# A change to a kernel

A Trainium2 kernel in raw Bass. Each change is traced through the code before it is run; then its result is given, and at the end why.

## The inputs

From the reference program:

~~~python
kernel_name = 'mk_adj_preln_d4_adj_r2_af1c97'
~~~

The reference program's inputs, by name, type and shape:

~~~text
x: float32 [1354, 256]
adj: float32 [1354, 1354]
L0_gnn_weight: float32 [256, 256]
L0_gnn_learnable_diag_1: float32 [256]
L0_gnn_bias: float32 [256]
L1_gnn_W_sa: float32 [256, 256]
L1_gnn_a_sa: float32 [1, 512]
L1_gnn_W_gcnb: float32 [256, 256]
L1_gnn_b_gcnb: float32 [256]
L1_gnn_Wa: float32 [1, 512]
L1_gnn_ba: float32 [1]
L1_gnn_Wb: float32 [1, 512]
L1_gnn_bb: float32 [1]
L2_gnn_W_stack: float32 [2, 256, 512]
L3_gnn_W1: float32 [256, 64]
L3_gnn_W2: float32 [64, 64]
L3_gnn_W3: float32 [256, 64]
L3_gnn_U1: float32 [2, 256, 256]
L3_gnn_U2: float32 [2, 256, 256]
L3_gnn_U3: float32 [2, 256, 256]
L3_gnn_gamma: float32 [256]
L3_gnn_beta: float32 [256]
~~~

## The kernel

This version passes the check below. Parts that the changes do not touch are left out, as marked.

~~~python
from contextlib import ExitStack
import concourse.bass as bass
from concourse import mybir
F32 = mybir.dt.float32
F32R = mybir.dt.float32r
U32 = mybir.dt.uint32
ALU = mybir.AluOpType
ACT = mybir.ActivationFunctionType
AX = mybir.AxisListType
P = 128
N = 1354
NT = -(-N // P)
NP = NT * P
D = 256
KB = D // P
BANK = 512
CHUNKS = [(c, min(BANK, N - c)) for c in range(0, N, BANK)]
LN_EPS = 1e-5
SLOPE = 0.01
P_NUC = 0.9
RT = 4
PIECES = [(0, 4), (4, 8), (8, NT)]
BASE_BITS = 0x38000000
TOP_BIT = 26
SEARCH_BITS = 27
# ... lines 26 to 31 stand in the diff
GA = {name: NT * k for k, name in enumerate(["L0", "L1b", "L1a", "L2a", "L2b", "A0", "A1"])}
STR = {name: NT * k for k, name in enumerate(["L2a", "L2b", "A0", "A1"])}
GAL1A = [GA["L1b"] + 2 * t + 2 for t in range(NT)]
GAL1B = [GA["L1b"] + 2 * t + 1 for t in range(NT)]
SCO = {name: NT * k for k, name in enumerate(["L2a", "L2b", "A0", "A1"])}
MSK = {name: NT * k for k, name in enumerate(["L1a", "L2a", "L2b"])}
KEEP = {name: NT * k for k, name in enumerate(["A0", "A1"])}
WPREP = {name: k + 1 for k, name in enumerate(["L0", "L1", "L1r", "L2a", "L2b", "L3q", "L3a"])}
NORM = {name: k + 1 for k, name in enumerate(["L0", "L1", "L2", "L3", "end"])}
def wait(eng, sem, value):
    if isinstance(value, int) and value <= 0:
        return
    eng.wait_ge(sem, value)
def pipeline(eng, *steps, peel=3, first=0, ring=2):
    def turn(t, place, static):
        for lag, step in steps:
            if static and not 0 <= t - lag < NT:
                continue
            step(t - lag, (place - lag) % ring)
    for t in range(first, peel):
        turn(t, t % ring, True)
    if peel < NT:
        assert (NT - peel) % ring == 0
        with eng.Fori(peel, NT - ring + 1, ring) as t:
            for k in range(ring):
                turn(t + k, (peel + k) % ring, False)
    for t in range(NT, NT + max(lag for lag, _ in steps)):
        turn(t, t % ring, True)
# ... lines 60 to 67 left out
def build(nc, x, adjT, w0, d0, b0, w_sa, a_sa, w_gc, b_gc, wa, ba, wb, bb, w_l2, w1, w2, w3, u1, u2, u3, gamma,
          beta, out):
    with ExitStack() as ctx:
        def sb(name, shape, dt=F32, at=ctx):
            return at.enter_context(nc.sbuf_tensor(name, shape, dt))
        def sem(name):
            return ctx.enter_context(nc.semaphore(name))
# ... lines 75 to 82 left out
        FH = sb("feat_hi", [P, NT, D + 2], F32R)
        FL = sb("feat_lo", [P, NT, D + 2], F32R)
        sb("feat_rest", [P, 16])
        with ExitStack() as whole:
            L1S = sb("e_strip", [P, 2, NP], F32, whole)
# ... lines 88 to 91 left out
        SL = sb("strip_lo_buf", [P, 2, NT, P], F32R)
        TMP = sb("tmp", [P, NP])
        with ExitStack() as whole:
            UW = sb("u_weights", [P, KB, 4 * D], F32, whole)
        WH = sb("w_hi_buf", [P, KB, 520], F32R)
        WL = sb("w_lo_buf", [P, KB, 520], F32R)
        W12 = sb("w12", [P, KB, 64])
        ident = sb("ident", [P, P])
        onezero = sb("onezero", [P, NT, 2])
        ticks = sb("ticks", [P, 48])
        bcast = sb("bcast", [P, D])
        stats = sb("stats", [P, NT, 6])
        mv = sb("mean_var", [P, NT, 2])
        var = sb("var_eps", [P, NT])
# ... lines 106 to 117 stand in the diff
        flags = sb("flags", [P, 3])
        real = sb("real_row", [P, 1])
        flag_i = sb("flag_int", [1, 3], U32)
        vab = sb("vab", [P, NT, 3])
        tab = sb("tab", [P, NT, 2])
        bab = sb("bab", [P, 2])
        d1 = sb("d1", [P, KB])
        hT_H = SH[:, 0, 0:KB * RT, :].rearrange("p (k r) i -> p k r i", k=KB)
        hT_L = SL[:, 0, 0:KB * RT, :].rearrange("p (k r) i -> p k r i", k=KB)
        rows_in = TMP[:, 0:RT * D].rearrange("p (r d) -> p r d", r=RT)
        raw = TMP[:, 0:KB * 520].rearrange("p (k n) -> p k n", k=KB)
        strip = TMP[:, :].rearrange("p (j i) -> p j i", j=NT)
        expt = [Y[:, :, :].rearrange("p t d -> p (t d)")[:, b * NP:(b + 1) * NP] for b in range(2)]
        l1_strip = [*expt, L1S[:, 1, :]]
# ... lines 132 to 148 left out
        with ExitStack() as scope:
            E = sb("e_rows", [P, NT, N], F32, scope)
# ... lines 151 to 153 left out
            with ExitStack() as s5:
                EQ = sb("is_tie", [P, NT, N], mybir.dt.uint8, s5)
# ... lines 156 to 165 left out
        tie_row = [L1S[:, b, 0:N] for b in range(2)]
        kept_t = [TMP[:, :], ET2[:, :]]
# ... lines 168 to 174 left out
        ld_x = [sem(f"ld_x_{k}") for k in range(len(PIECES))]
        ld_adj, ld_small, ld_l1, ld_w, ld_late, stored = (sem(n) for n in (
            "ld_adj", "ld_small", "ld_l1", "ld_w", "ld_late", "stored"))
        consts = sem("consts")
        raw_ready = sem("raw_ready")
        w_hi, w_lo = sem("w_hi"), sem("w_lo")
        w12_t, w12_c, w12_m, w12_d = (sem(n) for n in ("w12_t", "w12_c", "w12_m", "w12_d"))
        var_ready, std_ready, norm_ready = sem("var_ready"), sem("std_ready"), sem("norm_ready")
        h_rows = sem("h_made")
        staged = sem("rows_staged")
        turned = sem("rows_turned")
        turn_hi, turn_lo = sem("turn_hi"), sem("turn_lo")
        projected = sem("projected")
        proj_hi, proj_read = sem("proj_hi"), sem("proj_read")
        strip_hi, strip_lo = sem("strip_hi"), sem("strip_lo")
        gathered, gather_read = sem("gathered"), sem("gather_read")
        q_staged, scored, maxed, exped = (sem(n) for n in ("q_staged", "scored", "maxed", "exped"))
        strip_turned, masked, kept = sem("strip_turned"), sem("masked"), sem("kept")
        z_summed, scored_z, e_raw = sem("z_summed"), sem("lrelu_made"), sem("e_raw")
        gate_in, gate_out = sem("gate_in"), sem("gate_out")
        sig_out, x_l1 = sem("sig_out"), sem("x_l1")
        ld_u, ld_strip = sem("ld_u"), [sem(f"ld_strip_{b}") for b in range(2)]
        s_gathered, s_scaled, y_from_h = sem("s_gathered"), sem("s_scaled"), sem("y_from_h")
        t_gathered, t_scaled, t_turned, t_copied, t_product, t_done, flag_read = (sem(n) for n in (
            "t_gathered", "t_scaled", "t_turned", "t_copied", "t_product", "t_done", "flag_read"))
        cand_ready, act_step = sem("cand_ready"), sem("act_step")
        flag_ready, flag_sum = sem("flag_ready"), sem("flag_sum")
# ... lines 202 to 207 stand in the diff
        fin, x_beta = sem("final_rows"), sem("x_plus_beta")
        dve_mid, dve_tail, dve_seq = (sem(n) for n in ("dve_mid", "dve_tail", "dve_seq"))
        fin_a = sem("final_scaled")
        block = ctx.enter_context(nc.Block())
        def w_rows(w):
            return w.rearrange("(k p) n -> p k n", p=P)
        def jrows(tile):
            return tile[:, 0:NP].rearrange("p (j i) -> p j i", j=NT)
        def turned_bank(b):
            return TP[:, BANK * b:BANK * b + D].rearrange("p (k i) -> p k i", k=KB)
        def turned_width(t, r):
            if r % 2:
                return t * P - P, 2 * P
            if isinstance(t, int) and t == NT - 1:
# ... lines 222 to 234 left out
        def cols(t):
            return bass.ds(t * P, P)
        @block.sync
        def _(sp):
# ... lines 239 to 286 left out
            sp.wait_ge(strip_turned, SCO["A0"] + NT)
# ... lines 288 to 292 left out
            for k, (t0, t1) in enumerate(PIECES):
                sp.wait_ge(fin, k + 1)
                full = min(t1, N // P)
                sp.dma_start(out[t0 * P:full * P, :].rearrange("(t p) d -> p t d", p=P),
                             Y[:, t0:full, :]).then_inc(stored, 16)
            sp.dma_start(out[full * P:N, :], Y[0:N - full * P, full, :]).then_inc(stored, 16)
# ... lines 299 to 305 left out
        def _(pool):
# ... lines 307 to 314 left out
            pool.affine_select(out=real[:, :], in_=onezero[:, 0, 1:2], compare_op=ALU.is_ge, fill=1.0,
                               base=-(N - (NT - 1) * P), pattern=[[0, 1]], channel_multiplier=1).then_inc(consts, 1)
            def stage_q(s0, kb, src_hi, src_lo, dst_hi, dst_lo):
                def step(t, b):
                    wait(pool, scored, s0 + t - 1)
                    pool.tensor_copy(dst_hi(b), src_hi[:, 0:kb, cols(t)])
                    pool.tensor_copy(dst_lo(b), src_lo[:, 0:kb, cols(t)]).then_inc(q_staged, 1)
# ... lines 322 to 326 left out
            for name in ("L2a", "L2b"):
                pool.wait_ge(proj_read, PJ[name] + NT)
                pool.wait_ge(proj_hi, PJ[name] + NT)
                pipeline(pool, (0, q_l2(SCO[name])))
            for name, pj in (("A0", "L3q"), ("A1", "L3a")):
                pool.wait_ge(proj_read, PJ[pj] + NT)
                pool.wait_ge(proj_hi, PJ[pj] + NT)
                pipeline(pool, (0, q_a(SCO[name])))
                if name == "A0":
# ... lines 336 to 338 left out
                    pool.tensor_tensor(X[:, :, :], X[:, :, :], bet[:, :].rearrange("p (a d) -> p a d", a=1).broadcast_to(
                        [P, NT, D]), ALU.add).then_inc(x_beta, 1)
        @block.scalar
        def _(act):
# ... lines 343 to 349 left out
            def stage_norm(p0):
                def step(t, r):
                    wait(act, turned, p0 + t - 3)
                    act.activation(rows_in[:, r:r + 1, :], X[:, bass.ds(t, 1), :], ACT.Relu,
                                   bias=nmr[:, bass.ds(t, 1)], scale=rstd[:, bass.ds(t, 1)]).then_inc(staged, 1)
                return step
            def stage_copy(p0, src):
                def step(t, r):
                    wait(act, turned, p0 + t - 3)
                    act.activation(rows_in[:, r:r + 1, :], src[:, bass.ds(t, 1), :], ACT.Copy).then_inc(staged, 1)
                return step
            def turn(p0):
                def step(t, r):
                    wait(act, turned, p0 + t + 1)
                    wait(act, projected, p0 + t - 2 - r % 2)
                    act.activation(hT_H[:, :, r, :], turned_bank(r % 2), ACT.Copy).then_inc(turn_hi, 1)
                return step
            def evac(p0, *parts):
                def step(t, r):
                    wait(act, projected, p0 + t + 1)
                    ins = None
                    for part in parts:
                        done = part(t, r)
                        ins = ins if done is None else done
                    ins.then_inc(proj_hi, 1)
                return step
            def project_rows(p0, stage, *parts, peel=7, before=()):
                pipeline(act, (2, turn(p0)), (0, stage), *before, (4, evac(p0, *parts)), peel=peel, ring=RT)
# ... lines 378 to 383 left out
            def copy_part(dst, bank, c0, n, scale=None):
                def part(t, r):
                    b = r % 2
                    if scale is None:
                        return act.activation(dst(t), pbank[b][bank][:, c0:c0 + n], ACT.Copy)
                    return act.activation(dst(t), pbank[b][bank][:, c0:c0 + n], ACT.Copy,
                                          scale=scale[:, bass.ds(t, 1)])
                return part
            def hi_of_tmp(name, src):
                def step(t, b):
                    wait(act, masked, MSK[name] + t + 1)
                    wait(act, gathered, GA[name] + t - 1)
                    act.activation(SH[:, b, :, :], jrows(src[b]), ACT.Copy).then_inc(strip_hi, 1)
                return step
            def exp_l2(s0):
                def step(t, b):
                    wait(act, maxed, s0 + t + 1)
                    wait(act, strip_turned, s0 + t - 1)
                    act.activation(expt[b][:, 0:N], SC[:, 0:N], ACT.Exp, bias=nmax[:, bass.ds(t, 1)],
                                   accum_out=zsum[:, bass.ds(t, 1)]).then_inc(exped, 1)
# ... lines 404 to 409 left out
            project_rows(PJ["L0"], stage_norm(PJ["L0"]), copy_part(lambda t: F1[:, bass.ds(t, 1), 0:D], 0, D, D))
# ... lines 411 to 418 left out
            project_rows(
                PJ["L1"], stage_norm(PJ["L1"]), copy_part(lambda t: F1[:, bass.ds(t, 1), 0:D + 2], 0, 0, D + 2),
# ... lines 421 to 423 left out
            def z_l1(t):
# ... lines 425 to 427 left out
                for j in range(NT):
                    ins = act.activation(z[:, j, :], SLB[:, cols(t)], ACT.Identity, bias=vab[:, j, 2:3])
                ins.then_inc(z_summed, 1)
            def exp_l1(t):
                act.wait_ge(scored_z, t + 1)
                act.activation(l1_strip[t % 3], l1_strip[t % 3], ACT.Exp, scale=-1.0).then_inc(e_raw, 1)
            def gate_l1(t):
                act.wait_ge(gate_in, t + 1)
                act.activation(tab[:, t, :], tab[:, t, :], ACT.Exp, scale=-1.0).then_inc(gate_out, 1)
# ... lines 437 to 450 left out
            def norm_h(t, r=0):
                act.activation(H[:, bass.ds(t, 1), :], X[:, bass.ds(t, 1), :], ACT.Relu, bias=nmr[:, bass.ds(t, 1)],
                               scale=rstd[:, bass.ds(t, 1)]).then_inc(h_rows, 1)
            for name in ("L2a", "L2b"):
# ... lines 455 to 459 left out
                project_rows(
                    PJ[name], stage_norm(PJ[name]) if name == "L2a" else stage_copy(PJ[name], H), copy_part(lambda t: FH[:, bass.ds(t, 1), 0:D], 0, 0, D),
                    turned_part(lambda c, n: TH[:, :, bass.ds(c, n)], 2),
# ... lines 463 to 465 left out
                pipeline(act, (0, exp_l2(SCO[name])), (1, hi_of_tmp(name, [TMP, TMP])))
# ... lines 467 to 471 left out
            project_rows(
                PJ["L3q"], stage_norm(PJ["L3q"]), lambda t, r: act.activation(relu_sum[:, bass.ds(t, 1)], var[:, bass.ds(t, 1)], ACT.Copy),
                turned_part(lambda c, n: TQH[:, :, bass.ds(c, n)], 1), before=[(1, norm_h)])
            def exp_a(s0):
                def step(t, b):
                    wait(act, maxed, s0 + t + 1)
                    act.activation(E[:, bass.ds(t, 1), :], [SC, TP][b][:, 0:N], ACT.Exp, bias=nmax[:, bass.ds(t, 1)],
                                   accum_out=zsum[:, bass.ds(t, 1)]).then_inc(exped, 1)
                return step
            def coarse(name):
                out2 = UA[:, :, :].rearrange("p t d -> p (t d)")
                before = COARSE_BITS["A0"] if name == "A1" else 0
                with act.Fori(0, COARSE_BITS[name], 1) as i:
                    act.wait_ge(cand_ready, i + (before + 1))
                    for k in range(2 * ACT_TILES):
                        t = DVE_TILES + k // 2
                        if k >= 2:
                            act.wait_ge(act_step, i * (2 * ACT_TILES) + (before * 2 * ACT_TILES + k - 1))
                        act.activation(out2[:, (k % 2) * N:(k % 2 + 1) * N], E[:, t, :],
                                       [ACT.Relu, ACT.Sign][k % 2], bias=nudged[:, t:t + 1],
                                       accum_out=[relu_sum, sign_sum][k % 2][:, t:t + 1]).then_inc(act_step, 1)
            def strip_of_turned(name):
                def step(t, b):
                    wait(act, strip_turned, SCO[name] + t + 1)
# ... lines 496 to 501 stand in the diff
                act.activation(FG[:, t, D:2 * D], s_half(t), ACT.Copy, scale=rcol[:, t:t + 1]).then_inc(s_scaled, 1)
            def scale_t(t):
                act.wait_ge(t_gathered, t + 1)
                if t >= 2:
                    act.wait_ge(t_turned, t - 1)
                act.activation(UR[:, t % 2, 0:D], t_bank(t)[:, 0:D], ACT.Copy, scale=rrow[:, t:t + 1])
                act.activation(UR[:, t % 2, D:2 * D], t_bank(t)[:, D:2 * D], ACT.Copy,
                               scale=rcol[:, t:t + 1]).then_inc(t_scaled, 1)
            def copy_t(t):
                act.wait_ge(t_turned, t + 1)
                if t >= 2:
                    act.wait_ge(t_product, t - 1)
                for b in range(2):
                    ins = act.activation(UT[:, t % 2, 2 * KB * b:2 * KB * (b + 1), :],
                                         OUT[b][:, :].rearrange("p (k i) -> p k i", k=2 * KB), ACT.Copy)
                ins.then_inc(t_copied, 1)
            def out_t(t):
                act.wait_ge(t_product, t + 1)
                act.activation(Y[:, t, :], t_z, ACT.Copy).then_inc(t_done, 1)
            def finish_t(t0, t1):
                scale_t(t0)
                for t in range(t0, t1):
                    if t + 1 < t1:
                        scale_t(t + 1)
                    copy_t(t)
                    out_t(t)
            pipeline(act, (0, exp_a(SCO["A0"])))
            coarse("A0")
            for t in range(NT):
# ... lines 531 to 537 stand in the diff
            project_rows(
                PJ["L3a"], stage_copy(PJ["L3a"], UA), copy_part(lambda t: H[:, bass.ds(t, 1), :], 0, D, D),
                turned_part(lambda c, n: TQH[:, :, bass.ds(c, n)], 1))
            pipeline(act, (0, exp_a(SCO["A1"])))
# ... lines 542 to 548 stand in the diff
            def last(t):
                act.activation(Y[:, bass.ds(t, 1), :], Y[:, bass.ds(t, 1), :], ACT.Identity,
                               bias=nmr[:, bass.ds(t, 1)], scale=rstd[:, bass.ds(t, 1)]).then_inc(fin_a, 1)
            each_tile(act, last)
        @block.tensor
        def _(pe):
            def turn(p0):
                def step(t, r):
                    b = r % 2
                    wait(pe, staged, p0 + t + 1)
                    wait(pe, turn_hi, p0 + t - 1)
                    wait(pe, turn_lo, p0 + t - 1)
                    for k in range(KB):
                        ins = pe.transpose(TP[:, BANK * b + k * P:BANK * b + (k + 1) * P],
                                           rows_in[:, r, k * P:(k + 1) * P], ident[:, :])
                    ins.then_inc(turned, 1)
# ... lines 565 to 588 left out
                def step(t, r):
                    wait(pe, turn_lo, p0 + t + 1)
                    wait(pe, turn_hi, p0 + t + 1)
                    body(t, r).then_inc(projected, 1)
# ... lines 593 to 600 left out
            def project_rows(p0, body, peel=7):
                pipeline(pe, (1, turn(p0)), (3, project(p0, body)), peel=peel, ring=RT)
            def gather(name, *groups):
                def step(t, b):
                    wait(pe, strip_hi, STR[name] + t + 1)
                    wait(pe, strip_lo, STR[name] + t + 1)
                    wait(pe, gather_read, GA[name] + t - 1)
                    for c0, fh, fl, n in groups:
                        for m, (left, right) in enumerate([(SH, fh), (SL, fh), (SH, fl)]):
                            for j in range(NT):
                                ins = pe.matmul(OUT[b][:, c0:c0 + n], left[:, b, j, :], right[:, j, 0:n],
                                                start=(m == 0 and j == 0), stop=(m == 2 and j == NT - 1))
                    ins.then_inc(gathered, 1)
# ... lines 614 to 635 left out
                def step(t, b):
                    wait(pe, strip_hi, STR[name] + t + 1)
                    wait(pe, gather_read, GA[name] + t - 1)
                    for j in range(NT):
                        ins = pe.matmul(OUT[b][:, 0:D], ADJ[:, b, j, :], H[:, j, :], start=(j == 0), stop=(j == NT - 1))
                    ins.then_inc(gathered, 1)
                return step
            def scores_l2(s0):
                def step(t, b):
                    wait(pe, q_staged, s0 + t + 1)
                    wait(pe, exped, s0 + t)
                    for c, n in CHUNKS:
                        for m, (q, k2) in enumerate([(QH, TH), (QL, TH), (QH, TL)]):
                            for k in range(KB):
                                ins = pe.matmul(SC[:, c:c + n], q[:, b, k, :], k2[:, KB + k, c:c + n],
                                                start=(m == 0 and k == 0), stop=(m == 2 and k == KB - 1))
                    ins.then_inc(scored, 1)
                return step
            def turn_l2(s0, m0):
                def step(t, b):
                    wait(pe, exped, s0 + t + 1)
                    wait(pe, masked, m0 + t)
                    for j in range(NT):
                        ins = pe.transpose(TP[:, j * P:(j + 1) * P], expt[b][:, j * P:(j + 1) * P], ident[:, :])
                    ins.then_inc(strip_turned, 1)
                return step
            def scores_a(s0):
                def step(t, b):
                    wait(pe, q_staged, s0 + t + 1)
                    wait(pe, exped, s0 + t - 1)
                    for c, n in CHUNKS:
                        for m, (q, k2) in enumerate([(AQH, TQH), (AQL, TQH), (AQH, TQL)]):
                            ins = pe.matmul([SC, TP][b][:, c:c + n], q[:, b, :], k2[:, 1, c:c + n], start=(m == 0),
                                            stop=(m == 2))
                    ins.then_inc(scored, 1)
                return step
            def turn_a(name):
                def step(t, b):
                    wait(pe, kept, KEEP[name] + t + 1)
                    wait(pe, strip_hi, STR[name] + t - 1)
                    for j in range(NT):
                        ins = pe.transpose(turned_a[b][:, j, :], kept_t[b][:, j * P:(j + 1) * P], ident[:, :])
                    ins.then_inc(strip_turned, 1)
                return step
            one = (0, FH, FL, D)
# ... lines 681 to 689 left out
            pipeline(pe, (0, gather_l0), peel=NT)
# ... lines 691 to 721 left out
            for name in ("L2a", "L2b"):
# ... lines 723 to 726 left out
                if name != "L2a":
                    pe.wait_ge(exped, SCO[name])
# ... lines 729 to 731 left out
                pipeline(pe, (0, scores_l2(SCO[name])), (1, turn_l2(SCO[name], MSK[name])), (2, gather(name, one)))
# ... lines 733 to 761 left out
            def raised(name, k):
                pe.wait_ge(flag_ready, 2 * (name == "A1") + k + 1)
                pe.matmul(flag_out[:, k:k + 1], onezero[:, 0, 0:1], flags[:, k:k + 1], start=True,
                          stop=True).then_inc(flag_sum, 1)
                pe.wait_ge(flag_read, 2 * (name == "A1") + k + 1)
# ... lines 767 to 776 left out
            for name, pj in (("A0", "L3q"), ("A1", "L3a")):
                pe.wait_ge(proj_read, PJ[pj] + NT)
                pe.wait_ge(proj_hi, PJ[pj] + NT)
                pipeline(pe, (0, scores_a(SCO[name])))
                pe.wait_ge(exped, SCO[name] + NT)
                if name == "A0":
# ... lines 783 to 813 left out
                pipeline(pe, (0, turn_a(name)), (1, gather_whole(name)))
                if name == "A0":
                    pe.wait_ge(w_lo, WPREP["L3a"])
                    pe.wait_ge(gather_read, GA["A0"] + NT)
                    project_rows(PJ["L3a"], proj_l3a)
        @block.vector
        def _(dve):
# ... lines 821 to 833 left out
            def stat(t, src):
                return dve.bn_stats(stats[:, bass.ds(t, 1), :], src[:, bass.ds(t, 1), :])
            def norm_stats(name):
# ... lines 837 to 839 left out
                dve.tensor_scalar(var[:, :], mv[:, :, 1], LN_EPS, None, ALU.add).then_inc(var_ready, 1)
                dve.wait_ge(std_ready, NORM[name])
                then(dve.reciprocal(rstd[:, :], std[:, :]))
                dve.scalar_tensor_tensor(out=nmr[:, :], in0=mv[:, :, 0], scalar=-1.0, in1=rstd[:, :], op0=ALU.mult,
                                         op1=ALU.mult).then_inc(norm_ready, 1)
# ... lines 845 to 848 left out
                def step(t, r):
                    wait(dve, turn_hi, p0 + t + 1)
                    wait(dve, projected, p0 + t - 2 - r % 2)
                    dve.tensor_tensor(hT_L[:, :, r, :], turned_bank(r % 2), hT_H[:, :, r, :].bitcast(F32),
                                      ALU.subtract).then_inc(turn_lo, 1)
# ... lines 854 to 861 left out
                def step(t, r):
                    wait(dve, projected, p0 + t + 1)
                    wait(dve, proj_hi, p0 + t + 1)
                    body(t, r).then_inc(proj_read, 1)
                return step
            def project_rows(p0, body, peel=7):
                pipeline(dve, (2, turn(p0)), (4, evac(p0, body)), peel=peel, ring=RT)
            def lo_of_turned(t, r, dst_lo, dst_hi, banks):
                ins = None
                for c, n, src, which in turned_products(t, r, banks):
                    ins = lo(dst_lo[:, which, bass.ds(c, n)], src, dst_hi[:, which, bass.ds(c, n)])
# ... lines 873 to 876 left out
                def step(t, b):
                    wait(dve, gathered, g0 + t + 1)
                    body(t, b).then_inc(gather_read, 1)
                return step
            one = lambda a, t: a[:, bass.ds(t, 1)]
            row = lambda a, t, n=D: a[:, bass.ds(t, 1), 0:n]
# ... lines 883 to 888 left out
            then(dve.tensor_scalar(d1[:, :], d1[:, :], 1.0, None, ALU.add))
            dve.wait_ge(ld_w, LD["L0"])
            for k in range(KB):
                ins = dve.tensor_scalar(raw[:, k, D:2 * D], raw[:, k, 0:D], d1[:, k:k + 1], None, ALU.mult)
# ... lines 893 to 896 left out
            def evac_l0(t, r):
                b = r % 2
                link0(t, 1, dve.tensor_tensor(row(X, t), row(X, t), pbank[b][0][:, 0:D], ALU.add))
                return dve.tensor_tensor(row(X, t), row(X, t), bcast[:, :], ALU.add)
# ... lines 901 to 904 left out
            for k in range(KB):
                for side in range(2):
                    then(dve.tensor_tensor_reduce(out=junk[:, :], in0=raw[:, k, D + 6:D + 6 + D],
                                                  in1=abc[:, side * D:(side + 1) * D], scale=1.0, scalar=0.0,
                                                  op0=ALU.mult, op1=ALU.add, accum_out=wlr[:, k, side:side + 1]))
# ... lines 910 to 917 left out
            def sum_column(t, b):
                dve.tensor_reduce(one(colsum, t), AT[:, bass.ds(t, 1), :], AX.X, ALU.add).then_inc(col_sums, 1)
            dve.wait_ge(ld_adj, 16 * NT)
            pipeline(dve, (0, sum_column), (0, read(GA["L0"], read_l0)))
# ... lines 922 to 924 left out
            then(dve.tensor_scalar(colsum, colsum, 1.0, 1e-12, ALU.add, ALU.max))
            then(dve.reciprocal(rcol, colsum))
            def evac_l1(t, r):
                b = r % 2
                dve.tensor_copy(row(F2, t), pbank[b][1][:, 0:D])
                return dve.tensor_copy(vab[:, bass.ds(t, 1), :], pbank[b][0][:, D + 2:D + 5])
# ... lines 931 to 937 left out
            for c in range(2):
                ins = dve.tensor_scalar(vab[:, :, c:c + 1], vab[:, :, c:c + 1], bab[:, c:c + 1], None, ALU.add)
            then(ins)
            def lrelu_l1(t):
                dve.wait_ge(z_summed, t + 1)
                z = l1_strip[t % 3]
                dve.scalar_tensor_tensor(out=z, in0=z, scalar=SLOPE, in1=z, op0=ALU.mult,
                                         op1=ALU.max).then_inc(scored_z, 1)
            def mask_l1(t):
                dve.wait_ge(e_raw, t + 1)
                e = jrows(l1_strip[t % 3])
                dve.scalar_tensor_tensor(out=e, in0=AT[:, :, cols(t)], scalar=0.0, in1=e, op0=ALU.not_equal,
                                         op1=ALU.mult).then_inc(masked, 1)
            def read_l1b(t):
                dve.wait_ge(gathered, GAL1B[t])
                dve.tensor_tensor(tab[:, t, :], OUT[0][:, D:D + 2], vab[:, t, 0:2], ALU.add).then_inc(gate_in, 1)
                dve.tensor_copy(rowsum[:, t:t + 1], OUT[0][:, D + 2:D + 3])
                dve.tensor_tensor(U1B[:, t, :], OUT[0][:, 0:D], bgc[:, :], ALU.add).then_inc(gather_read, 1)
            link_t = chain(dve_tail, 5)
            def read_l1a(t):
                dve.wait_ge(gate_out, t + 1)
                dve.tensor_scalar(tab[:, t, :], tab[:, t, :], 1.0, None, ALU.add).then_inc(dve_tail, 1)
                dve.wait_ge(gathered, GAL1A[t])
                link_t(t, 2, dve.tensor_scalar(den[:, t:t + 1], OUT[1][:, D:D + 1], 1e-5, None, ALU.add))
                dve.tensor_tensor(den[:, t:t + 1], den[:, t:t + 1], tab[:, t, 0:1], ALU.mult).then_inc(dve_tail, 1)
                link_t(t, 4, dve.reciprocal(tab[:, t, 1:2], tab[:, t, 1:2]))
                dve.reciprocal(ra[:, t:t + 1], den[:, t:t + 1])
                link_t(t, 5, dve.tensor_scalar(U1B[:, t, :], U1B[:, t, :], tab[:, t, 1:2], None, ALU.mult))
                dve.scalar_tensor_tensor(out=U1B[:, t, :], in0=OUT[1][:, 0:D], scalar=ra[:, t:t + 1],
                                         in1=U1B[:, t, :], op0=ALU.mult, op1=ALU.add).then_inc(gather_read, 1)
            def add_piece(k):
                t0, t1 = PIECES[k]
                dve.wait_ge(sig_out, k + 1)
                then(dve.tensor_tensor(X[:, t0:t1, :], X[:, t0:t1, :], U1B[:, t0:t1, :], ALU.add))
# ... lines 972 to 990 left out
            then(dve.tensor_scalar(rowsum, rowsum, 1.0, 1e-12, ALU.add, ALU.max))
            then(dve.reciprocal(rrow, rowsum))
            norm_stats("L2")
            for b in range(2):
                ins = dve.memset(expt[b][:, N:NP], 0.0)
            ins.then_inc(pads, 1)
            mark(x_l1)
            for name in ("L2a", "L2b"):
# ... lines 999 to 1009 left out
                def top(t, b):
                    wait(dve, scored, SCO[name] + t + 1)
                    dve.tensor_reduce(one(nmax, t), SC[:, 0:N], AX.X, ALU.max, negate=True).then_inc(maxed, 1)
                def mask(t, b):
                    wait(dve, strip_turned, SCO[name] + t + 1)
                    wait(dve, strip_hi, STR[name] + t)
                    wait(dve, strip_lo, STR[name] + t)
                    dve.tensor_tensor(strip, TPS, AT[:, :, cols(t)], ALU.mult).then_inc(masked, 1)
# ... lines 1018 to 1022 left out
                def read_l2(t, b):
                    wait(dve, exped, SCO[name] + t + 1)
                    link2(t, 1, dve.reciprocal(one(rz, t), one(zsum, t)))
                    link2(t, 2, dve.scalar_tensor_tensor(out=vrow[:, :], in0=OUT[b][:, 0:D], scalar=one(rz, t),
                                                         in1=row(H, t), op0=ALU.mult, op1=ALU.add))
                    ins = dve.scalar_tensor_tensor(out=row(H, t), in0=vrow[:, :], scalar=SLOPE, in1=vrow[:, :],
                                                   op0=ALU.mult, op1=ALU.max)
                    if last:
                        link2(t, 3, ins)
                        link2(t, 4, dve.tensor_tensor(row(X, t), row(X, t), row(H, t), ALU.add))
                        ins = stat(t, X)
                    return ins
                pipeline(dve, (0, top), (1, mask), (1, lo_masked), (2, read(GA[name], read_l2)))
# ... lines 1036 to 1042 left out
            def evac_l3q(t, r):
                both = lo_of_turned(t, r, TQL, TQH, 1)
                return dve.memset(one(mass, t), 0.0) if both is None else both
            project_rows(PJ["L3q"], evac_l3q)
            dve.wait_ge(consts, 7)
            for name in ("A0", "A1"):
                def top_a(t, b):
                    wait(dve, scored, SCO[name] + t + 1)
                    dve.tensor_reduce(one(nmax, t), [SC, TP][b][:, 0:N], AX.X, ALU.max, negate=True).then_inc(maxed, 1)
                pipeline(dve, (0, top_a))
                dve.wait_ge(exped, SCO[name] + NT)
                n = int(name == "A1")
                dve.tensor_scalar(target, zsum, P_NUC, None, ALU.mult)
                for kt in kept_t:
                    ins = dve.memset(kt[:, N:NP], 0.0)
                then(ins)
                def search(s, turns, base, own):
# ... lines 1060 to 1063 left out
                    def search_turn(i):
# ... lines 1065 to 1073 left out
                        if own < NT:
                            dve.tensor_scalar(nudged, cand, -(1.0 - 2.0 ** -20), None,
                                              ALU.mult).then_inc(cand_ready, 1)
                        first = done[0]
                        for t in range(own):
                            if t >= 2:
                                reached(first + t - 1)
                            last = counted(dve.scalar_tensor_tensor(
                                out=kept_t[t % 2][:, 0:N], in0=E[:, t, :], scalar=cand[:, t:t + 1], in1=E[:, t, :],
                                op0=ALU.is_ge, op1=ALU.mult, accum_out=mass[:, t:t + 1]))
                        counted(dve.tensor_single_scalar(bits.bitcast(U32), bits.bitcast(U32), 1,
                                                         ALU.logical_shift_right))
                        if own < NT:
                            dve.wait_ge(act_step, i * (2 * ACT_TILES) + ((n * COARSE_BITS["A0"] + 1) * 2 * ACT_TILES))
                            reached(counted(dve.scalar_tensor_tensor(
                                out=acc[:, own:], in0=sign_sum[:, own:], scalar=float(N), in1=nudged[:, own:],
                                op0=ALU.add, op1=ALU.mult)))
                            last = counted(dve.scalar_tensor_tensor(
                                out=mass[:, own:], in0=acc[:, own:], scalar=-0.5, in1=relu_sum[:, own:],
                                op0=ALU.mult, op1=ALU.add))
                        reached(last)
                        reached(counted(dve.tensor_tensor(keep, mass, target, ALU.is_ge)))
                        reached(counted(dve.tensor_tensor(cand, cand, keep, ALU.mult)))
# ... lines 1097 to 1105 left out
                then(dve.tensor_single_scalar(upper.bitcast(U32), cut.bitcast(U32),
                                              (1 << (TOP_BIT + 1 - COARSE_BITS[name])) - 1, ALU.bitwise_or))
                then(dve.tensor_scalar(upper, upper, 1.0 + 2.0 ** -23, None, ALU.mult))
# ... lines 1109 to 1115 left out
                def look_below(s, base):
                    def below_upper(t):
                        if t >= 2:
                            dve.wait_ge(s, base + 2 * t - 1)
                        dve.scalar_tensor_tensor(out=kept_t[t % 2][:, 0:N], in0=E[:, t, :], scalar=upper[:, t:t + 1],
                                                 in1=E[:, t, :], op0=ALU.is_lt, op1=ALU.mult,
                                                 accum_out=below[:, t:t + 1]).then_inc(s, 1)
                    below_upper(0)
                    for t in range(NT):
# ... lines 1125 to 1127 left out
                        dve.max(t8[:, t, :], kept_t[t % 2][:, 0:N]).then_inc(s, 1)
# ... lines 1129 to 1134 left out
                    next_step(dve.tensor_tensor(in9[:, :, 0], zsum, below, ALU.subtract))
                    next_step(dve.tensor_tensor_scan(flat9(sum9), flat9(same_tile), flat9(in9), 0.0, ALU.mult, ALU.add))
                    next_step(dve.tensor_tensor(m8, sum9[:, :, 0:8], wide(target, 8), ALU.is_ge))
                    dve.tensor_reduce(over, m8, AX.X, ALU.add).then_inc(s, 1)
                    next_step(dve.scalar_tensor_tensor(out=y8, in0=m8, scalar=4.0, in1=t8, op0=ALU.mult, op1=ALU.add),
                              2)
                    next_step(dve.tensor_reduce(acc, y8, AX.X, ALU.min))
                    next_step(dve.tensor_tensor(upper, upper, acc, ALU.min))
                    next_step(dve.tensor_tensor(m8, t8, wide(upper, 8), ALU.is_ge))
                    dve.tensor_reduce(acc, m8, AX.X, ALU.add).then_inc(s, 1)
                    next_step(dve.tensor_tensor(short, m8[:, :, 7], over, ALU.add), 2)
                    next_step(dve.tensor_tensor(acc, acc, short, ALU.add))
                    next_step(dve.tensor_single_scalar(short, acc, 8.0, ALU.is_gt))
                    next_step(dve.tensor_tensor(over, in9[:, :, 0], target, ALU.is_ge))
                    return done[0]
                def mass_above(s, base, dst):
                    dve.tensor_tensor(m8, t8, wide(upper, 8), ALU.is_gt).then_inc(s, 1)
                    dve.wait_ge(s, base + 1)
                    dve.tensor_tensor(m8, m8, t8, ALU.mult).then_inc(s, 1)
                    dve.wait_ge(s, base + 2)
                    dve.tensor_reduce(dst, m8, AX.X, ALU.add).then_inc(s, 1)
                    dve.wait_ge(s, base + 3)
                    dve.tensor_tensor(dst, dst, in9[:, :, 0], ALU.add).then_inc(s, 1)
                    dve.wait_ge(s, base + 4)
                    return base + 4
                def raised_flag(k, flag, done):
                    done(dve.tensor_tensor(flag[:, NT - 1:], flag[:, NT - 1:], real[:, :], ALU.mult))
# ... lines 1162 to 1170 left out
                then(dve.tensor_tensor(open_, short, over, ALU.max))
                unsettled = raised_flag(0, open_, then)
                def settle_ties():
                    m = second_look[name]
                    m1 = mass_above(m, 0, strict)
                    m2 = look_below(m, m1)
                    m3 = mass_above(m, m2, above)
                    m4 = m3 + 5
                    for k, ins in enumerate([
                            lambda: dve.tensor_tensor(strict, strict, above, ALU.subtract),
                            lambda: dve.tensor_tensor(strict, strict, over, ALU.mult),
                            lambda: dve.tensor_tensor(strict, strict, above, ALU.add),
                            lambda: dve.tensor_tensor(tied, short, over, ALU.max),
                            lambda: dve.tensor_tensor(tied, tied, open_, ALU.mult)], 1):
                        ins().then_inc(m, 1)
                        dve.wait_ge(m, m3 + k)
                    for t in range(NT):
                        dve.tensor_scalar(EQ[:, t, :], E[:, t, :], upper[:, t:t + 1], 0.0, ALU.is_equal, ALU.add,
                                          accum_out=ties[:, t:t + 1]).then_inc(m, 1)
                    dve.wait_ge(m, m4 + NT)
                    m5 = m4 + NT
                    for k, (dst, left, right, op) in enumerate([
                            (acc, upper, ties, ALU.mult), (acc, acc, strict, ALU.add), (acc, acc, target, ALU.is_lt),
                            (bad, strict, target, ALU.is_ge), (bad, bad, acc, ALU.max), (bad, bad, tied, ALU.mult)], 1):
# ... lines 1195 to 1197 left out
                    def step(ins):
                        m6[0] += 1
                        ins.then_inc(m, 1)
                        dve.wait_ge(m, m6[0])
                    any_bad = raised_flag(1, bad, step)
                    with dve.If(any_bad >= 1):
                        g = general[name]
                        b1 = search(g, SEARCH_BITS, 0, NT)
                        for t in range(NT):
                            if t >= 2:
                                dve.wait_ge(g, b1 + t - 1)
                            dve.scalar_tensor_tensor(out=kept_t[t % 2][:, 0:N], in0=E[:, t, :], scalar=cut[:, t:t + 1],
                                                     in1=E[:, t, :], op0=ALU.is_gt, op1=ALU.mult,
                                                     accum_out=strict[:, t:t + 1]).then_inc(g, 1)
                        for t in range(NT):
                            dve.tensor_scalar(EQ[:, t, :], E[:, t, :], cut[:, t:t + 1], None,
                                              ALU.is_equal).then_inc(g, 1)
                        dve.tensor_copy(upper, cut).then_inc(g, 1)
                        dve.memset(tied, 1.0).then_inc(g, 1)
                        dve.wait_ge(g, b1 + 2 * NT + 2)
                    s = tie_step[name]
                    dve.reciprocal(acc, upper).then_inc(s, 1)
                    dve.tensor_tensor(qlim, target, strict, ALU.subtract).then_inc(s, 1)
                    dve.tensor_scalar(tied, tied, -2.0 * N, 2.0 * N + 1.0, ALU.mult, ALU.add).then_inc(s, 1)
                    dve.wait_ge(s, 3)
                    dve.tensor_tensor(qlim, qlim, acc, ALU.mult).then_inc(s, 1)
                    dve.wait_ge(s, 4)
                    dve.tensor_tensor(qlim, qlim, tied, ALU.add).then_inc(s, 1)
                    dve.wait_ge(s, 5)
                def drop_ties(t):
# ... lines 1228 to 1240 stand in the diff
                                             in1=E[:, bass.ds(t, 1), :], op0=ALU.is_ge, op1=ALU.mult,
                                             accum_out=one(zkept, t)).then_inc(kept, 1)
                link_a = chain(dve_tail, 1)
                link_y = chain(dve_mid, 1) if name == "A1" else None
                def read_a(t, b):
                    wait(dve, kept, KEEP[name] + t + 1)
                    link_a(t, 1, dve.reciprocal(one(rkept, t), one(zkept, t)))
                    if name == "A0":
                        return dve.tensor_scalar(row(UA, t), OUT[b][:, 0:D], one(rkept, t), None, ALU.mult)
                    link_y(t, 1, dve.scalar_tensor_tensor(out=row(Y, t), in0=OUT[b][:, 0:D], scalar=one(rkept, t),
                                                          in1=row(Y, t), op0=ALU.mult, op1=ALU.add))
# ... lines 1252 to 1265 stand in the diff
                if name == "A0":
                    dve.wait_ge(y_from_h, 1)
                    dve.wait_ge(ld_w, LD["L3a"])
                    mark(raw_ready)
                    split_w("L3a", WL[:, :, 0:2 * D], raw[:, :, 0:2 * D], WH[:, :, 0:2 * D])
                    def evac_l3a(t, r):
                        b = r % 2
                        lo_of_turned(t, r, TQL, TQH, 1)
                        return dve.tensor_tensor(row(Y, t), row(Y, t), pbank[b][0][:, 0:D], ALU.add)
                    project_rows(PJ["L3a"], evac_l3a)
            norm_stats("end")
            dve.wait_ge(ld_late, 32)
            dve.wait_ge(x_beta, 1)
            for t0, t1 in PIECES:
                dve.wait_ge(fin_a, t1)
                then(dve.tensor_tensor(Y[:, t0:t1, :], Y[:, t0:t1, :],
                                       gam[:, :].rearrange("p (a d) -> p a d", a=1).broadcast_to([P, t1 - t0, D]),
                                       ALU.mult))
                dve.tensor_tensor(Y[:, t0:t1, :], Y[:, t0:t1, :], X[:, t0:t1, :], ALU.add).then_inc(fin, 1)
# ... lines 1285 to 1287 left out
def kernel(**inputs):
# ... lines 1289 to 1295 left out
    inputs["x"][:N] = x
    inputs["adjT"] = _np.zeros((NP, NP), adj.dtype)
    inputs["adjT"][:N, :N] = adj.T
# ... lines 1299 to 1304 left out
    args.append(nc.dram_tensor("out_rows", (N, D), _mybir.dt.float32, kind="ExternalOutput").ap())
# ... lines 1306 to 1308 left out
~~~

## The check

Each version is built for the chip and then run in the instruction-level simulator with its race detector on. The run must end, and the outputs must be finite and agree with the reference within bounds. A version can fail by a data race, a semaphore race, a deadlock, NaN or inf, wrong values, a read of memory that it has not written, or a refusal by the build. The simulator fills memory that was never written with NaN and refuses most reads of bytes that still belong to an earlier tile.

## Change 1, to the kernel above

~~~diff
--- before.py
+++ after.py
@@ -26,6 +26,7 @@
 COARSE_BITS = {"A0": 5, "A1": 8}
 ACT_TILES = 4
 T_BANKS = 5
+LIFT = 2.0 ** 60
 T_FIRST = 2
 DVE_TILES = NT - ACT_TILES
 PJ = {name: NT * k for k, name in enumerate(["L0", "L1", "L2a", "L2b", "L3q", "L3a"])}
@@ -106,12 +107,12 @@
         std = sb("std", [P, NT])
         rstd = sb("rstd", [P, NT])
         nmr = sb("neg_mean_rstd", [P, NT])
-        small = sb("small", [P, 33, NT])
+        small = sb("small", [P, 34, NT])
         nmax, zsum, rz, rowsum, rrow, colsum, rcol = (small[:, k, :] for k in range(7))
         cut, mass, bits, cand, keep, zkept, rkept, target = (small[:, 7 + k, :] for k in range(8))
         den, rden, ra = (small[:, 15 + k, :] for k in range(3))
-        nudged, relu_sum, sign_sum, upper, below, above, strict, ties, qlim, short, over, acc, open_, tied, bad = (
-            small[:, 18 + k, :] for k in range(15))
+        nudged, relu_sum, sign_sum, upper, below, above, strict, ties, qlim, short, over, acc, open_, tied, bad, lifted = (
+            small[:, 18 + k, :] for k in range(16))
         top8 = sb("top8", [P, 2, NT, 8])
         run9 = sb("run9", [P, 2, NT, 9])
         same_tile = sb("same_tile", [P, NT, 9])
@@ -202,6 +203,7 @@
         general = {name: sem(f"general_{name}") for name in KEEP}
         tie_step = {name: sem(f"tie_step_{name}") for name in KEEP}
         second_look = {name: sem(f"second_look_{name}") for name in KEEP}
+        limit_ready, row_diff = sem("limit_ready"), sem("row_diff")
         pads = sem("pads")
         col_sums = sem("col_sums")
         dve_done = sem("dve_done")
@@ -496,6 +498,13 @@
                     wait(act, gathered, GA[name] + t - 1)
                     act.activation(ADJ[:, b, :, :], turned_a[b], ACT.Copy).then_inc(strip_hi, 1)
                 return step
+            def diff_row(name):
+                def step(t, b):
+                    wait(act, kept, KEEP[name] + t)
+                    wait(act, row_diff, KEEP[name] + t)
+                    act.activation(tie_row[1], E[:, bass.ds(t, 1), :], ACT.Identity, bias=lifted[:, bass.ds(t, 1)],
+                                   scale=LIFT).then_inc(row_diff, 1)
+                return step
             def scale_s(t):
                 act.wait_ge(s_gathered, min(t + 2 - t % 2, NT))
                 act.activation(FG[:, t, 0:D], s_half(t), ACT.Copy, scale=rrow[:, t:t + 1])
@@ -531,7 +540,8 @@
                 scale_s(t)
             finish_t(0, T_FIRST)
             act.wait_ge(projected, PJ["L3q"] + NT)
-            pipeline(act, (0, strip_of_turned("A0")))
+            act.wait_ge(limit_ready, 1)
+            pipeline(act, (0, diff_row("A0")), (1, strip_of_turned("A0")))
             split_w("L3a", WH[:, :, 0:2 * D], raw[:, :, 0:2 * D])
             act.wait_ge(gather_read, GA["A0"] + NT)
             act.wait_ge(w_lo, WPREP["L3a"])
@@ -542,7 +552,8 @@
             coarse("A1")
             finish_t(T_FIRST, NT)
             act.wait_ge(projected, PJ["L3a"] + NT)
-            pipeline(act, (0, strip_of_turned("A1")))
+            act.wait_ge(limit_ready, 2)
+            pipeline(act, (0, diff_row("A1")), (1, strip_of_turned("A1")))
             act.wait_ge(var_ready, NORM["end"])
             act.activation(std[:, :], var[:, :], ACT.Sqrt).then_inc(std_ready, 1)
             act.wait_ge(norm_ready, NORM["end"])
@@ -1228,13 +1239,11 @@
                     s = tie_step[name]
                     dve.tensor_tensor_scan(tie_row[0], EQ[:, t, :], EQ[:, t, :], 0.0, ALU.add,
                                            ALU.max).then_inc(s, 1)
-                    dve.wait_ge(s, 5 + 3 * t + 1)
+                    dve.wait_ge(s, 5 + 2 * t + 1)
+                    dve.wait_ge(row_diff, KEEP[name] + t + 1)
                     dve.scalar_tensor_tensor(out=tie_row[1], in0=tie_row[0], scalar=qlim[:, t:t + 1],
-                                             in1=EQ[:, t, :], op0=ALU.is_ge, op1=ALU.mult).then_inc(s, 1)
-                    dve.wait_ge(s, 5 + 3 * t + 2)
-                    dve.scalar_tensor_tensor(out=E[:, t, :], in0=tie_row[1], scalar=-2.0, in1=E[:, t, :],
-                                             op0=ALU.mult, op1=ALU.add).then_inc(s, 1)
-                    dve.wait_ge(s, 5 + 3 * t + 3)
+                                             in1=tie_row[1], op0=ALU.is_lt, op1=ALU.add).then_inc(s, 1)
+                    dve.wait_ge(s, 5 + 2 * t + 2)
                 def keep_e(t, b):
                     wait(dve, strip_turned, SCO[name] + t - 1)
                     dve.scalar_tensor_tensor(out=kept_t[b][:, 0:N], in0=E[:, bass.ds(t, 1), :], scalar=one(upper, t),
@@ -1252,14 +1261,20 @@
                     return stat(t, Y)
                 def keep_untied(t, b):
                     drop_ties(t)
-                    keep_e(t, b)
+                    wait(dve, strip_turned, SCO[name] + t - 1)
+                    dve.scalar_tensor_tensor(out=kept_t[b][:, 0:N], in0=tie_row[1], scalar=1.0, in1=E[:, t, :],
+                                             op0=ALU.is_ge, op1=ALU.mult, accum_out=one(zkept, t)).then_inc(kept, 1)
+                def set_limit():
+                    dve.tensor_scalar(lifted, upper, -LIFT, None, ALU.mult).then_inc(limit_ready, 1)
                 with dve.If(unsettled < 1):
+                    set_limit()
                     mark(flag_ready)
                     mark(flag_read)
                     dve.wait_ge(t_done, T_FIRST if name == "A0" else NT)
                     pipeline(dve, (0, keep_e), (2, read(GA[name], read_a)), peel=NT)
                 with dve.If(unsettled >= 1):
                     settle_ties()
+                    set_limit()
                     dve.wait_ge(t_done, T_FIRST if name == "A0" else NT)
                     pipeline(dve, (0, keep_untied), (2, read(GA[name], read_a)), peel=NT)
                 dve.wait_ge(gather_read, GA[name] + NT)
~~~

### Trace

1. Hunks in order.
   - Constants: `LIFT = 2.0 ** 60`.
   - `small` grows from 33 to 34 rows of NT; `lifted` is row 33.
   - Semaphores `limit_ready` and `row_diff` are added.
   - Scalar: `diff_row` reads `E` and `lifted`, writes `tie_row[1]`, increments `row_diff`.
   - Scalar, A0 and A1: a wait on `limit_ready`, and `strip_of_turned` moves to lag 1.
   - Vector `drop_ties`: two instructions per tile instead of three, and no write to `E`.
   - Vector `keep_untied`: an own product with `tie_row[1]` replaces `keep_e`. `set_limit` is added to both branches.

2. Shapes. NT = ceil(1354/128) = 11. The slices used are 18 + k for k in 0..14 before and 0..15 now, so the last index is 33, inside 34. Fifteen names plus `lifted` make sixteen. Growth is 44 bytes per partition. Hidden allocations prevent a total, and this growth is small.

3. Pipeline indices on Scalar. `peel=3`, `ring=2`, and (11-3) % 2 = 0. Turn 0 runs `diff_row(0)` and skips strip(-1). Turn 1 runs `diff_row(1)` and strip(0) with b = (1-1)%2 = 0. In the loop, t=3 has place 1, so strip(2) gets b=0; t=4 has place 0, so strip(3) gets (0-1)%2 = 1. The tail turn 11 skips diff(11) and runs strip(10) with b=0. Each strip therefore keeps the parity of its tile, which matches `turned_a[b]` on TensorE.

4. Does `limit_ready` arrive in both branches? `set_limit()` stands first under `unsettled < 1` and after `settle_ties()` under `unsettled >= 1`; exactly one branch runs per name. Counts are 1 after A0 and 2 after A1, as waited. Vector issues it before waiting on `t_done`. Scalar has finished `finish_t(0, T_FIRST)` before waiting for 1, and `finish_t(T_FIRST, NT)` before waiting for 2. Neither side waits on something queued behind the other's wait.

5. Deadlock in the steady pipeline? The question is whether lag 1 on the strips closes a cycle.
   - Scalar turn t: diff(t) needs `kept` KEEP+t, that is tile t-1, then strip(t-1) needs `strip_turned` of tile t-1.
   - TensorE turn t: `turn_a(t)` needs `kept` t+1 and `strip_hi` t-1, that is strip(t-2), then gather(t-1) needs strip(t-1).
   - Vector turn t: keep(t) needs `row_diff` t+1 and `strip_turned` t-1, then read(t-2) needs gather(t-2).

   For t=0, diff(0) has no kept wait, raises `row_diff` to 1, and keep(0) proceeds. For t=1, diff(1) needs kept 1; keep(1) then follows. At t=5, keep(5) needs diff(5), which needs keep(4) and sits behind strip(3), which needs `turn_a(3)`; that needs keep(3) and strip(1). Read(3) needs gather(3), behind `turn_a(4)`, with kept 5 already met, and needs strip(3), behind diff(4). At t=10, diff(10) needs kept 10; strip(10) in the tail needs `turn_a(10)`, then gather(10) and read(10) drain. Every edge goes to an earlier tile or an earlier stage. For A1, KEEP is 11 and the counts shift together. No cycle.

6. The settled branch never waits on `row_diff`. Scalar still issues 11 increments per name, so the count is 11 before A1. A1's first diff waits for `row_diff` 11 and Vector's A1 wait starts at 12. No stale count satisfies a wait early, and Scalar is the only writer of that semaphore.

7. `tie_row[1]` ordering in the unsettled branch. Diff(t) writes it; Vector waits `row_diff` KEEP+t+1, updates it in place, waits on `s`, then reads it in the instruction that increments `kept`. Diff(t+1) waits `kept` KEEP+t+1. That completion covers both the read and the earlier update. The in-place operation uses identical addresses, element by element, with two fp32 inputs. The Trainium skill's VectorE page gives a two-tensor instruction no 2-port split, so the overlap hazard described there does not apply.

8. Tie counts. `settle_ties` ends with `s` at 5. Tile 0: scan gives 6, waited as 5+0+1; combine gives 7, waited as 5+2. Tile 10: 26 and 27 against 5+21 and 5+22. Removed lines leave no wait at the old stride in the printed code. `tie_row[0]` is rewritten only after the previous combine was waited for.

9. Who writes `lifted` before its read? `set_limit` covers all 11 columns; `limit_ready` increments on that instruction. `upper` is settled by `next_step` or `then` in the first path, and by the waits on `m` or `g` in the second. A1's rewrite of `lifted` follows Vector's wait on gathered A0 tiles; gather(10) needs strip(10), issued on Scalar after diff(10). The PSUM page of the Trainium skill calls the ScalarE queue strict FIFO, and diff(10)'s read precedes that strip.

10. `E`. Vector no longer writes it in `drop_ties`, so Scalar's reads race with nothing there. `exp_a` of A1 rewrites `E` later on the same engine, behind strips, the L3a projection and `maxed`. Before A0, Vector has waited `exped` and its `limit_ready` follows, so diff reads finished rows.

11. Does `tie_row[1]` share bytes with live data? `L1S` is allocated in a scope that closes, and lines 88 to 91 are left out, so its sharers, `ADJ` among the candidates, are not visible. Old `tie_row` writes occurred in the same interval: after `t_done` T_FIRST for A0 and NT for A1, alongside the strips. The new writes begin after the corresponding Scalar `finish_t`, and after `projected` for L3q or L3a. The change does run them in the settled branch as well, so an overlap would now show there. No printed line establishes one.

12. Arithmetic. The affine is one fused step: LIFT·E − LIFT·upper. Power-of-two scaling makes `lifted` exact and equality gives exactly 0. Normal candidates sit at or above `BASE_BITS` = 2^-15, whose spacing is 2^-38; lifted, that is 2^22. A larger value therefore gives at least about 2^22, and a smaller value a large negative number. Adding 0 or 1 and testing `>= 1.0` keeps larger values, drops smaller values, and keeps ties only for `rank < qlim`. The old code dropped ties for `rank >= qlim`, which is the same set. With untied rows, `tied` = 0 makes `qlim` gain 2N+1, so all equals stay. Magnitudes near 2^60 are finite. A threshold far below 2^-15 could make lifted gaps less than 1, but ordinary score rows give no sign of that.

13. Operand legality. `diff_row` takes an SBUF input [P,1,N], a [P,1] pointer bias and an immediate scale, writing fp32 SBUF. The combine uses a pointer scalar and two SBUF inputs starting at partition 0. No PSUM or quadrant issue arises.

14. Weighing. No printed line leads to a failure. The riskiest new access is Scalar's write of `tie_row[1]` while Vector may still use the previous row; `wait(act, kept, KEEP[name] + t)` closes it. The remaining doubt is the hidden sharing of `L1S` and very small thresholds. The forecast is a pass.

Verdict before the run: it passes the check (chance of passing: 75 in 100).

### Result

The version passed the check.

## Why change 1 passed

A near version failed with a data race:

~~~text
RaceCondition: Single-core race (core 0)
WRITE(e_strip) without proper synchronization with prior op READ(e_strip) which is DVE instruction #1048, but this WRITE is only synchronized with DVE instructions through #1047.
[cut]
~~~

From that version to this one:

~~~diff
--- before.py
+++ after.py
@@ -1242,5 +1242,5 @@
                     dve.wait_ge(s, 5 + 2 * t + 1)
                     dve.wait_ge(row_diff, KEEP[name] + t + 1)
-                    dve.scalar_tensor_tensor(out=tie_row[0], in0=tie_row[0], scalar=qlim[:, t:t + 1],
+                    dve.scalar_tensor_tensor(out=tie_row[1], in0=tie_row[0], scalar=qlim[:, t:t + 1],
                                              in1=tie_row[1], op0=ALU.is_lt, op1=ALU.add).then_inc(s, 1)
                     dve.wait_ge(s, 5 + 2 * t + 2)
@@ -1263,5 +1263,5 @@
                     drop_ties(t)
                     wait(dve, strip_turned, SCO[name] + t - 1)
-                    dve.scalar_tensor_tensor(out=kept_t[b][:, 0:N], in0=tie_row[0], scalar=1.0, in1=E[:, t, :],
+                    dve.scalar_tensor_tensor(out=kept_t[b][:, 0:N], in0=tie_row[1], scalar=1.0, in1=E[:, t, :],
                                              op0=ALU.is_ge, op1=ALU.mult, accum_out=one(zkept, t)).then_inc(kept, 1)
                 def set_limit():
~~~

It holds because each tie row's next writer waits for that row's last reader. The scan of the next tile rewrites `tie_row[0]`. In the passing version its last reader is the combine, `out=tie_row[1], in0=tie_row[0]`, and `dve.wait_ge(s, 5 + 2 * t + 2)` waits for that before the scan is issued. The masked product then reads `tie_row[1]`, whose next writer is `diff_row` for the following tile, after `wait(act, kept, KEEP[name] + t)`.

The near version put the combine's result in `tie_row[0]`, so the product that increments `kept` became that row's last reader. Vector's next instruction on the row is the scan of the following tile, and for tiles 0 and 1 there is no wait for that product in between: the `s` wait ends at the combine, and `read_a`, at lag 2, does not run in those turns.

This fits the message: a READ of `e_strip` by DVE #1048 is uncovered, while synchronization reaches #1047. Likely #1048 is the product, #1047 the combine and the WRITE the next scan; the message does not name the writer.

The rule comes from the message: a WRITE needs synchronization with a prior READ. That it holds even on one engine follows from the code, where the uncovered writer is Vector's own scan. The Trainium skill measures same-engine read-after-write hazards, not this write-after-read, so harm on a chip is not run.

The trace in hindsight. The forecast was right. Step 8 decided the place where the near version broke: "`tie_row[0]` is rewritten only after the previous combine was waited for". Step 7 closed the other row through `kept`. Step 14 ranked the `tie_row[1]` write as riskiest, and that access is ordered as it said.

The recounts agree: 16 names end at row 33, `s` reaches 26 and 27 at tile 10, A1's Vector wait starts at 12, and a spacing of 2^-38 lifts to 2^22.

Step 11 rested on the left-out lines about who shares `L1S`, and step 12 partly on a guess about how small the limits get. The result settles both for the simulated inputs only; smaller limits are not run.

To carry over. When a change makes a later instruction read a scratch row that is rewritten every tile, check that the row's next writer, even on the same engine, waits for that new last reader and not only for the earlier one.
